# A change to a kernel

A Trainium2 kernel in Tile. Each change is traced through the code before it is run; then its result is given, and at the end why.

## The kernel

This version passes the check below. Parts that the changes do not touch are left out, as marked.

~~~python
from contextlib import ExitStack
import concourse.bass as bass
import concourse.tile as tile
from concourse import mybir
from concourse.masks import make_identity
from concourse._compat import with_exitstack
F32 = mybir.dt.float32
AF = mybir.ActivationFunctionType
ALU = mybir.AluOpType
AX = mybir.AxisListType
PSUM = bass.MemoryType.PSUM
DRAM = bass.MemoryType.DRAM
P = 128
TB = 1024
TQ = 256
NP = 7
ADD, SUB = ALU.add, ALU.subtract
SLOT_A = {1: 0, 2: 2, 4: 3, 3: 4, 5: 5, 6: 6, 7: 7}
SLOT_B = {1: 0, 2: 2, 3: 3, 4: 4, 5: 5, 6: 6, 7: 7}
@with_exitstack
def cond_resid_kernel(
    ctx: ExitStack,
# ... lines 23 to 35 left out
):
    nc = tc.nc
    B, S, D = x.shape
    E, _, F = wi.shape
    NCAT = W.shape[0]
    NX = g2.shape[1]
    DC = D // P
    NG = F // P // 4
    NBB = S // TB
    NB = B * NBB
    assert DC == 4 and NG == 4
    const = ctx.enter_context(tc.tile_pool(name="const", bufs=1))
    qp = ctx.enter_context(tc.tile_pool(name="q", bufs=4))
    xp = ctx.enter_context(tc.tile_pool(name="xr", bufs=1))
    wp = ctx.enter_context(tc.tile_pool(name="w", bufs=12))
    snp = ctx.enter_context(tc.tile_pool(name="sn", bufs=6))
    topp = ctx.enter_context(tc.tile_pool(name="top", bufs=6))
    yp = ctx.enter_context(tc.tile_pool(name="y", bufs=1))
    bigp = ctx.enter_context(tc.tile_pool(name="big", bufs=1))
    iop = ctx.enter_context(tc.tile_pool(name="io", bufs=2))
    small = ctx.enter_context(tc.tile_pool(name="small", bufs=1))
    ps = ctx.enter_context(tc.tile_pool(name="ps", bufs=2, space=PSUM))
    dram = ctx.enter_context(tc.tile_pool(name="dram", bufs=1, space=DRAM))
    label, cat = [], []
    def read_ids():
        ids = const.tile([1, 2, B], type_label.dtype, name="ids")
        nc.sync.dma_start(out=ids[:, 0, :], in_=type_label.rearrange("(o b) -> o b", o=1))
        nc.sync.dma_start(out=ids[:, 1, :], in_=cat_ids.rearrange("(o b) -> o b", o=1))
        for b in range(B):
            label.append(nc.sync.value_load(ids[0:1, 0, b : b + 1], min_val=0, max_val=E - 1))
        for b in range(B):
            cat.append(nc.sync.value_load(ids[0:1, 1, b : b + 1], min_val=0, max_val=NCAT - 1))
    ident = const.tile([P, P], F32, name="ident")
    make_identity(nc, ident)
    ones = const.tile([P, P], F32, name="ones")
# ... lines 71 to 77 left out
    NE = 2 + B
    units = [(e, blk) for e in range(2) for blk in range(NB)]
    units += [(2 + b, b * NBB + t) for b in range(B) for t in range(NBB)]
    ws = {
        (e, kind, part): dram.tile([P, 16, 512], F32, name=f"ws_{e}_{kind}_{part}")
        for e in range(NE)
        for kind in range(2)
        for part in "ost"
    }
    xr = {blk: dram.tile([P, 16, TQ], F32, name=f"xr_{blk}") for blk in range(NB)}
    ys = {
        (j, blk): dram.tile([P, DC, TB], F32, name=f"ys_{j}_{blk}")
        for j in range(NX)
        for blk in range(NB)
    }
    def sums_a(eng, pick, put):
        a11, a12, a21, a22 = pick(0, 0), pick(1, 0), pick(0, 1), pick(1, 1)
        for o, i0, i1, op in (
            (put(5), a21, a22, ADD),
            (put(7), a11, a21, SUB),
            (put(6), put(5), a11, SUB),
            (put(3), a12, put(6), SUB),
        ):
            eng.tensor_tensor(o, i0, i1, op)
            yield
    def prep_w(e, kind, eng):
        late = []
        def tick():
            for job in list(late):
                job[0] -= 1
                if job[0] <= 0:
                    job[1]()
                    late.remove(job)
        def load(g):
            t = bigp.tile([P, 2048], F32, tag="raw", bufs=1, name=f"pr_{e}_{kind}_{g}")
            cols = slice(g * P, (g + 1) * P)
            for c in range(DC):
                if kind == 0 and e < 2:
                    src = swi_v[:, e * DC + c, :, cols]
                elif kind == 0:
                    src = wi_v[:, bass.ds(label[e - 2] * DC + c, 1), :, cols]
                    src = src.rearrange("p o r f -> p (o r) f")
                elif e < 2:
                    src = swo_v[:, e * 4 + c, g, :]
                else:
                    src = wo_v[:, bass.ds(label[e - 2] * 4 + c, 1), g, :]
                    src = src.rearrange("p o d -> p (o d)")
                dst = t[:, c * 512 : (c + 1) * 512]
                if kind == 0:
                    dst = dst.rearrange("p (r f) -> p r f", r=4)
                nc.sync.dma_start(out=dst, in_=src)
            return t
        raws = {0: load(0)}
        for _ in range(6):
            yield
        for g in range(NG):
            new = lambda part: bigp.tile(
                [P, 2048], F32, tag=part, bufs=1, name=f"p{part}_{e}_{kind}_{g}"
            )
            raw = raws[g].rearrange("p (a b c d f) -> p a b c d f", a=2, b=2, c=2, d=2)
            ts, to, tt = new("s"), new("o"), new("t")
            vs = ts.rearrange("p (s b d f) -> p s b d f", s=4, b=2, d=2)
            vo = to.rearrange("p (a c s f) -> p a c s f", a=2, c=2, s=4)
            vt = tt.rearrange("p (n s f) -> p n s f", n=4, s=4)
            def store(part, t, g=g):
                nc.sync.dma_start(
                    out=ws[e, kind, part][:, :, g * P : (g + 1) * P],
                    in_=t.rearrange("p (n f) -> p n f", n=16),
                )
            place = lambda n: SLOT_A[n] - 4
            for _ in sums_a(eng, lambda r, c: raw[:, r, :, c, :, :], lambda n: vs[:, place(n)]):
                tick()
                yield
            late.append([3, lambda t=ts, put=store: put("s", t)])
            for _ in sums_a(
                eng, lambda r, c: raw[:, :, r, :, c, :], lambda n: vo[:, :, :, place(n), :]
            ):
                tick()
                yield
            late.append([3, lambda t=to, put=store: put("o", t)])
            if g + 1 < NG:
                raws[g + 1] = load(g + 1)
            for _ in sums_a(
                eng, lambda r, c: vs[:, :, r, c, :], lambda n: vt[:, :, place(n), :]
            ):
                tick()
                yield
            late.append([3, lambda t=tt, put=store: put("t", t)])
        while late:
            tick()
            yield
    xraw = {}
    def load_x(n, lag):
        blk = units[n][1]
        b, t0 = divmod(blk, NBB)
        t = xraw[n] = xp.tile([P, 16, TQ], F32, tag="xr", name=f"x_{n}")
        dst = t.rearrange("p (c q) f -> p c q f", c=DC)
        xn = {}
        def fetch(k):
            r0 = t0 * TB + k * P
            xn[k] = iop.tile([P, D], F32, tag="xn", name=f"xn_{blk}_{k}")
            nc.sync.dma_start(out=xn[k], in_=x[b, r0 : r0 + P, :])
        fetch(0)
        fetch(1)
        for _ in range(lag):
            yield
        for k in range(TB // P):
            q, h = divmod(k, 2)
            pt = ps.tile([P, DC, P], F32, tag="m", name=f"pt_{blk}_{k}")
            for c in range(DC):
                nc.tensor.transpose(pt[:, c, :], xn[k][:, c * P : (c + 1) * P], ident)
            nc.scalar.activation(dst[:, :, q, h * P : (h + 1) * P], pt, AF.Copy)
            if k + 2 < TB // P:
                fetch(k + 2)
            yield
        nc.sync.dma_start(out=xr[blk], in_=t)
    def first_x():
        t = xraw[0] = xp.tile([P, 16, TQ], F32, tag="xr", name="x_0")
        dst = t.rearrange("p (c q) f -> p c q f", c=DC)
        half = []
        for h, tag in enumerate(("raw", "s")):
            xn = bigp.tile([P, 4, D], F32, tag=tag, bufs=1, name=f"xn_0_{h}")
# ... lines 200 to 203 left out
        for k in range(TB // P):
            h, k4 = divmod(k, 4)
            pt = ps.tile([P, DC, P], F32, tag="m", name=f"pt_0_{k}")
# ... lines 207 to 213 left out
    def reload_x(n):
        t = xraw[n] = xp.tile([P, 16, TQ], F32, tag="xr", name=f"x_{n}")
        nc.sync.dma_start(out=t, in_=xr[units[n][1]])
    x_ops = {}
    def x_sums(n, eng):
        v = xraw[n].rearrange("p (a b c d) f -> p a b c d f", a=2, b=2, c=2)
        raw = {(r, c): v[:, r, :, c, :, :] for r in range(2) for c in range(2)}
        b11, b12, b21, b22 = raw[0, 0], raw[0, 1], raw[1, 0], raw[1, 1]
        new = lambda k: topp.tile([P, 4, TQ], F32, tag="top", name=f"x{k}_{n}")
        def outer(o, i0, i1):
            for b in range(2):
                eng.tensor_tensor(o[:, b], i0[:, b], i1[:, b], SUB)
                yield
        def inner(i, quad):
            t = new(f"i{i}")
            s = lambda k: t[:, SLOT_B[k] - 4, :]
            pk = lambda r, c: quad[:, r, c, :]
            for k, i0, i1 in (
                (5, pk(0, 1), pk(0, 0)),
                (6, pk(1, 1), s(5)),
                (7, pk(1, 1), pk(0, 1)),
                (4, pk(1, 0), s(6)),
            ):
                x_ops[n, i, k] = s(k)
                eng.tensor_tensor(s(k), i0, i1, SUB)
                yield
            for k, (r, c) in {1: (0, 0), 2: (1, 0), 3: (1, 1)}.items():
                x_ops[n, i, k] = quad[:, r, c, :]
        sq = lambda t: t.rearrange("p (b d) f -> p b d f", b=2)
        yield from inner(1, b11)
        yield "next"
        if n == 0:
            yield from inner(2, b21)
            yield "next"
        t1, t2 = sq(new("t1")), sq(new("t2"))
        yield from outer(t1, b12, b11)
        yield from outer(t2, b22, t1)
        yield from inner(6, t2)
        yield "next"
        if n:
            yield from inner(2, b21)
            yield "next"
        yield from inner(5, t1)
        yield from outer(b12, b22, b12)
        yield "next"
        yield from inner(7, b12)
        yield from outer(b21, b21, t2)
        yield "next"
        yield from inner(4, b21)
        yield "next"
        yield from inner(3, b22)
        yield "next"
    SEQ_UP = [
# ... lines 267 to 270 left out
    I_UP = lambda n: [1, 6, 2, 5, 7, 4, 3] if n else [1, 2, 6, 5, 7, 4, 3]
    I_DN = [1, 2, 3, 7, 6, 5, 4]
    SNAP = {6: "b", 7: "c"}
    SLOTS_DN = []
    for j, i in enumerate(I_DN):
        head = ("z2", "x6", "y5", "x7")
        if j == 0:
            head = ("x1", "y5", "x6", "z2", "x7")
        elif j == NP - 1:
            head = ("x6", "y5", "x7", "z2")
        SLOTS_DN += [(i, name) for name in head]
        if j + 1 < NP:
            SLOTS_DN.append((I_DN[j + 1], "x1"))
        SLOTS_DN += [(i, "x4"), (i, "y3")]
    K_UP = list(dict.fromkeys(k for _, k, _ in SEQ_UP))
    w_order = []
    for n in range(len(units)):
        w_order += [(n, 0, i, k) for i in I_UP(n) for k in K_UP]
        w_order += [(n, 1, i, int(name[1])) for i, name in SLOTS_DN]
    w_tiles, w_next = {}, [0]
    queued = set()
    def ready(name):
        while any(name == other for other, _ in prep_bg):
            step(prep_bg)
        return name in queued
    def fetch_w(upto):
        while w_next[0] < min(upto, len(w_order)):
            n, kind, i, k = w_order[w_next[0]]
            e = units[n][0]
            if not ready((e, kind)):
                return
            w_next[0] += 1
            if (n, kind) == (0, 0) and begin.take(i, k):
                continue
            t = wp.tile([P, NG, P], F32, tag="w", name=f"w_{n}_{kind}_{i}_{k}")
            flat = t.rearrange("p g f -> p (g f)")
            si, sk = SLOT_A[i], SLOT_A[k]
            if si >= 4 and sk >= 4:
                nc.sync.dma_start(out=flat, in_=ws[e, kind, "t"][:, (si - 4) * 4 + sk - 4, :])
            elif si >= 4:
                nc.sync.dma_start(out=flat, in_=ws[e, kind, "s"][:, (si - 4) * 4 + sk, :])
            elif sk >= 4:
                nc.sync.dma_start(out=flat, in_=ws[e, kind, "o"][:, si * 4 + sk - 4, :])
            else:
                (a, c), (b, d) = divmod(si, 2), divmod(sk, 2)
                row, col = 2 * a + b, 2 * c + d
                if kind == 0 and e < 2:
                    nc.sync.dma_start(out=flat, in_=swi_v[:, e * DC + row, col, :])
                elif kind == 0:
                    src = wi_v[:, bass.ds(label[e - 2] * DC + row, 1), col, :]
                    nc.sync.dma_start(out=flat, in_=src.rearrange("p o f -> p (o f)"))
                elif e < 2:
                    nc.sync.dma_start(
                        out=t, in_=swo_v[:, e * 4 + row, :, col * P : (col + 1) * P]
                    )
                else:
                    src = wo_v[:, bass.ds(label[e - 2] * 4 + row, 1), :, col * P : (col + 1) * P]
                    nc.sync.dma_start(out=t, in_=src.rearrange("p o g f -> p (o g) f"))
            w_tiles[n, kind, i, k] = t
    class First:
        def __init__(self, y):
            qa = qp.tile([P, 4096], F32, tag="q", name="first_a")
            qs = qp.tile([P, 4096], F32, tag="q", name="first_s")
            yf = y.rearrange("p c q t -> p (c q t)")
            cut = lambda t, h: t[:, h * 2048 : (h + 1) * 2048].rearrange(
                "p (b d f) -> p b d f", b=2, d=2
            )
            self.q = {1: cut(qa, 0), 2: cut(yf, 0), 4: cut(yf, 1), 0: cut(qa, 1)}
            self.space = {5: cut(qs, 0), 6: cut(qs, 1), 7: self.q[0], 3: self.q[2]}
            self.late = []
            for i, (a, c) in ((1, (0, 0)), (2, (1, 0)), (0, (0, 1)), (4, (1, 1))):
                nc.sync.dma_start(
                    out=self.q[i], in_=swi_v[:, 2 * a : 2 * a + 2, 2 * c : 2 * c + 2, :]
                )
        def flush(self, keep=0):
            while len(self.late) > keep:
                o, t = self.late.pop(0)
                nc.sync.dma_start(out=o, in_=t)
        def outer(self, which):
            q = self.q
            for i in which:
                o = self.space[i]
                x0, x1, op = {
                    5: (q[0], q[4], ADD),
                    6: (q.get(5), q[1], SUB),
                    7: (q[1], q[0], SUB),
                    3: (q[2], q.get(6), SUB),
                }[i]
                for b in range(2):
                    nc.vector.tensor_tensor(o[:, b], x0[:, b], x1[:, b], op)
                q[i] = o
                si = (SLOT_A[i] - 4) * 4
                self.late.append(
                    (ws[0, 0, "s"][:, si : si + 4, :], o.rearrange("p b d f -> p (b d) f"))
                )
        def take(self, i, k):
            blk = {n: self.q[i][:, r, c, :] for n, (r, c) in
                   {1: (0, 0), 2: (1, 0), 0: (0, 1), 4: (1, 1)}.items()}
            if k in (1, 2, 4):
                if i in (1, 2, 5, 6):
                    w_tiles[0, 0, i, k] = blk[k].rearrange("p (g f) -> p g f", g=NG)
                    return True
                self.flush()
                return False
            t = wp.tile([P, 512], F32, tag="w", name=f"w_0_0_{i}_{k}")
            self.made[k] = t
            x0, x1, op = {
                5: (blk[0], blk[4], ADD),
                6: (self.made[5], blk[1], SUB),
                7: (blk[1], blk[0], SUB),
                3: (blk[2], self.made.get(6), SUB),
            }[k]
            nc.vector.tensor_tensor(t, x0, x1, op)
            w_tiles[0, 0, i, k] = t.rearrange("p (g f) -> p g f", g=NG)
            self.flush(1)
            si, sk = SLOT_A[i], SLOT_A[k] - 4
            o = ws[0, 0, "o"][:, si * 4 + sk, :] if si < 4 else ws[0, 0, "t"][:, (si - 4) * 4 + sk, :]
            self.late.append((o, t))
            return True
        made = {}
    w_used = [0]
    def used_w():
        w_used[0] += 1
        fetch_w(w_used[0] + 12)
    prep_bg, other_bg = [], []
    def step(bg):
        while bg:
            try:
                next(bg[0][1])
                return
            except StopIteration:
                bg.pop(0)
    pace = {}
    def paced(bg, rate):
        c = pace[id(bg)] = pace.get(id(bg), 0.0) + rate
        while c >= 1:
            step(bg)
            c -= 1
        pace[id(bg)] = c
    def advance(gen, count=None):
        while count is None or count > 0:
            mark = next(gen, "next")
            if mark:
                return True
            if count is not None:
                count -= 1
        return False
    INNER = {11: (0, 0), 12: (0, 1), 21: (1, 0), 22: (1, 1)}
    def qtile(n, name):
        return qp.tile([P, 4096], F32, tag="q", name=f"{name}_{n}")
    def blk_of(t, cc):
        r, q = INNER[cc]
        o = (r * 2 + q) * 1024
        return t[:, o : o + 1024].rearrange("p (g t) -> p g t", g=NG)
    def quad_of(y, q):
        m1, n1 = INNER[q]
        v = y[:, 2 * m1 : 2 * m1 + 2, 2 * n1 : 2 * n1 + 2, :]
        return v.rearrange("p m q t -> p m (q t)")
    def make_tops(n, H, i, quad, tops, y=None):
        def b(cc):
            v = blk_of(H[quad], cc)
            return v if y is None else v.rearrange("p (a b) t -> p a (b t)", a=2)
        def new(k):
            if y is None:
                t = topp.tile([P, NG, TQ], F32, tag="top", name=f"t_{n}_{i}_{k}")
                tops[i, k] = [t[:, g, :] for g in range(NG)]
                return t
            v = quad_of(y, {5: 21, 6: 12, 7: 22, 4: 11}[k])
            tops[i, k] = [v[:, g // 2, g % 2 * TQ : (g % 2 + 1) * TQ] for g in range(NG)]
            return v
# ... lines 441 to 450 left out
    def up(n, xg, tops, y):
        O = {}
# ... lines 453 to 462 left out
        for j, i in enumerate(I_UP(n)):
# ... lines 464 to 472 left out
            bank, sn, seed = {}, {}, {}
            def relu(q, cc):
                v = blk_of(O[q], cc)
                nc.scalar.activation(v, v, AF.Relu)
            def wide(cc):
                if i == 7:
                    nc.vector.tensor_tensor(
                        blk_of(O[12], cc), blk_of(O[21], cc), blk_of(O[22], cc), ADD
                    )
                elif i == 4:
                    v = blk_of(O[22], cc)
                    nc.vector.tensor_tensor(v, v, blk_of(O[21], cc), ADD)
                    relu(22, cc)
            done = False
            tg = make_tops(n, O, 1, 11, tops, y) if i == (5 if n else 3) else iter(())
            for s, (bk, k, d) in enumerate(SEQ_UP):
                first = (bk, k) in (("x", 1), ("y", 5))
                if first:
                    bank[bk, d] = ps.tile(
# ... lines 492 to 506 left out
                if k == 1:
                    z = bank["z", d] = ps.tile(
# ... lines 509 to 514 left out
                elif bk == "x" and k in SNAP:
                    t = snp.tile([P, 2, TQ], F32, tag="sn", name=f"us_{n}_{i}_{k}_{d}")
# ... lines 517 to 523 left out
                    if k == 7:
                        nc.vector.tensor_tensor(
                            half(dst, 22, d), bank["y", d], t, ADD
                        )
                        if d == 1 and i in final:
                            relu(dst, 22)
                elif bk == "z":
                    nc.scalar.activation(
                        half(dst, 11, d), p, AF.Relu if i in final else AF.Copy
                    )
                elif k == 4:
                    if store:
                        nc.scalar.activation(half(dst, 21, d), p, AF.Copy)
                    else:
                        nc.vector.tensor_tensor(
                            half(dst, 21, d), p, half(src, 21, d), ADD
                        )
                    if d == 1 and i in final:
                        relu(dst, 21)
                elif k == 3:
                    nc.vector.tensor_tensor(half(dst, 12, d), p, sn["b", d], ADD)
                    if d == 1 and i in final:
                        relu(dst, 12)
                for cc in {1: (11, 22), 3: (21,), 5: (12,)}.get(s, ()):
                    wide(cc)
                if n == 0 and i == 2:
                    for cc in {1: (11, 22), 2: (21,), 3: (12,)}.get(s, ()):
                        nc.scalar.activation(blk_of(O[21], cc), blk_of(O[11], cc), AF.Copy)
                if n == 0 and s == 2:
                    begin.outer({1: (), 2: (7,), 6: (3,)}.get(i, ()))
                if j < 6 and not done and s % (2 if j else 1) == 0:
                    done = advance(xg, 1)
                if s in (2, 4, 6, 9):
                    next(tg, None)
                paced(prep_bg, RATE_UP[n > 0][j])
                paced(other_bg, 0.5)
            if j < 6 and not done:
                advance(xg)
            for _ in tg:
                pass
        return O
    def down(n, H, tops, y, prepare):
        e, blk = units[n]
        plan = {
            1: ("store", 21, None),
            2: ("acc", 11, 21),
            3: ("store", 12, None),
            7: ("store", 22, None),
            6: ("acc", 21, 21),
            5: ("store", 22, None),
            4: ("acc", 21, 21),
        }
        quad = {1: 11, 2: 21, 3: 22, 7: 12, 6: 22, 5: 11, 4: 21}
        bank, sn = {}, {}
        def yb(q, cc):
            (m1, n1), (m2, n2) = INNER[q], INNER[cc]
            return y[:, 2 * m1 + m2, 2 * n1 + n2, :]
        def outer_sum(o, i0, i1):
            for cc in (11, 12, 21, 22):
                bl = lambda q: blk_of(H[q], cc)
                nc.vector.tensor_tensor(bl(o), bl(i0), bl(i1), SUB)
                yield
        def y_sums(m2, *pairs):
            for q, r in pairs:
                o = quad_of(y, q)[:, m2, :]
                nc.vector.tensor_tensor(o, o, quad_of(y, r)[:, m2, :], ADD)
        def chain(*gens):
            for g in gens:
                yield from g
        def operand(i, k):
            if k in (1, 2, 3):
                v = blk_of(H[quad[i]], {1: 11, 2: 21, 3: 22}[k])
                return [v[:, g, :] for g in range(NG)]
            return tops[i, k]
        def slot(i, name):
# ... lines 599 to 602 left out
            if first:
                bank[i, bk] = ps.tile([P, TQ], F32, tag=bk, name=f"d{bk}_{n}_{i}")
# ... lines 605 to 617 left out
            if k == 1:
                z = bank[i, "z"] = ps.tile([P, TQ], F32, tag="z", name=f"dz_{n}_{i}")
# ... lines 620 to 623 left out
            elif bk == "x" and k in SNAP:
                t = sn[i, SNAP[k]] = snp.tile(
# ... lines 626 to 643 left out
        jobs = {
# ... lines 645 to 647 left out
            7: lambda: chain(tp(6), outer_sum(21, 21, 22)),
            6: lambda: tp(5),
            5: lambda: tp(4),
            4: lambda: iter(()),
        }
        sums = {5: ((12, 21), (21, 22)), 4: ((12, 22), (22, 21))}
        at, second = {}, {}
        for i in I_DN:
            own = [s for s, (ii, name) in enumerate(SLOTS_DN) if ii == i and name != "x1"]
            at[min(own)] = i
            second[min(own) + 2] = i
        at[0] = at.pop(1)
        job = iter(())
        for s, (i, name) in enumerate(SLOTS_DN):
            if s in at:
                for _ in job:
                    pass
                job = jobs[at[s]]()
                y_sums(0, *sums.get(at[s], ()))
            elif s in second:
                y_sums(1, *sums.get(second[s], ()))
            slot(i, name)
            next(job, None)
            if name == "z2" and i != 1:
                next(job, None)
            prepare(s)
            paced(prep_bg, 0.05)
            paced(other_bg, 1)
        for _ in job:
            pass
        if n + 1 == len(units):
            return
        slot_y = 0 if e >= 2 else e + 1
        yf = y.rearrange("p c q t -> p c (q t)")
        if blk % NBB == 0:
            nc.vector.tensor_copy(gin[blk // NBB][:, slot_y, :], yf[:, :, 0])
        nc.sync.dma_start(out=ys[slot_y, blk], in_=yf)
    gin = [const.tile([P, NX, DC], F32, name=f"gin_{b}") for b in range(B)]
    gates = {}
    def gate(b, lag):
        g1t = [bigp.tile([P, 4, D], F32, tag=t, bufs=1, name=f"g1{t}_{b}") for t in ("raw", "o", "t")]
        for j in range(NX):
            nc.sync.dma_start(out=g1t[j], in_=g1_v[:, j * DC : (j + 1) * DC, :])
        g2b = bigp.tile([P, D, NX], F32, tag="s", bufs=1, name=f"g2b_{b}")
        nc.sync.dma_start(out=g2b, in_=g2.rearrange("(o d) n -> o d n", o=1).to_broadcast([P, D, NX]))
        for _ in range(lag):
            yield
        hid = small.tile([P, D], F32, tag="hid", name=f"hid_{b}")
        for k in range(NX * DC):
            j, c = divmod(k, DC)
            col = gin[b][:, j, c : c + 1]
            if k == 0:
                nc.vector.tensor_scalar(hid, g1t[j][:, c, :], col, None, ALU.mult)
            else:
                nc.vector.scalar_tensor_tensor(hid, g1t[j][:, c, :], col, hid, ALU.mult, ADD)
            yield
        pg = ps.tile([P, D], F32, tag="m", name=f"pg_{b}")
        nc.tensor.matmul(pg, lhsT=ones, rhs=hid, start=True, stop=True)
        yield
        act = bigp.tile([P, D], F32, tag="raw", bufs=1, name=f"act_{b}")
        nc.scalar.activation(act, pg, AF.Relu)
        yield
        prod = bigp.tile([P, NX, D], F32, tag="o", bufs=1, name=f"prod_{b}")
        for j in range(NX):
            nc.vector.tensor_tensor(prod[:, j, :], act, g2b[:, :, j], ALU.mult)
            yield
        logit = small.tile([P, NX], F32, tag="logit", name=f"logit_{b}")
        nc.vector.tensor_reduce(logit, prod, AX.X, ALU.add)
        mx = small.tile([P, 1], F32, tag="mx", name=f"mx_{b}")
        nc.vector.tensor_reduce(mx, logit, AX.X, ALU.max)
        nc.vector.tensor_scalar(logit, logit, mx, None, ALU.subtract)
        ex = small.tile([P, NX], F32, tag="ex", name=f"ex_{b}")
        nc.scalar.activation(ex, logit, AF.Exp)
        yield
        sm = small.tile([P, 1], F32, tag="sm", name=f"sm_{b}")
        nc.vector.tensor_reduce(sm, ex, AX.X, ALU.add)
        rs = small.tile([P, 1], F32, tag="rs", name=f"rs_{b}")
        nc.vector.reciprocal(rs, sm)
        g = small.tile([P, NX], F32, tag="g", name=f"g_{b}", bufs=2)
        nc.vector.tensor_scalar(g, ex, rs, None, ALU.mult)
        gates[b] = g
        yield
    NT = TB // P
    def layer1_weights(blk, lag):
        b = blk // NBB
        w1 = bigp.tile([P, DC, D], F32, tag="s", bufs=1, name=f"w1_{blk}")
        nc.sync.dma_start(out=w1, in_=W_v[:, bass.ds(cat[b] * DC, DC), :])
        brow = small.tile([1, D], F32, tag="brow", name=f"brow_{blk}")
        nc.sync.dma_start(out=brow, in_=bvec[bass.ds(cat[b], 1), :])
        bias = small.tile([P, D], F32, tag="bias", name=f"bias_{blk}")
        for _ in range(lag):
            yield
        for c in range(DC):
            v = w1[:, c, c * P : (c + 1) * P]
            nc.vector.tensor_tensor(v, v, ident, ADD)
        pb = ps.tile([P, D], F32, tag="m", name=f"pb_{blk}")
        nc.tensor.matmul(pb, lhsT=ones[0:1, :], rhs=brow, start=True, stop=True)
        nc.vector.tensor_copy(bias, pb)
        l1[blk] = (w1, bias)
        yield
    l1, po = {}, {}
    def layer1_mm(blk, t, mixed):
        po[t] = ps.tile([P, D], F32, tag="m", name=f"po_{blk}_{t}")
        for c in range(DC):
            nc.tensor.matmul(
                po[t], lhsT=mixed[:, c, :], rhs=l1[blk][0][:, c, :],
                start=(c == 0), stop=(c == DC - 1),
            )
    def layer1_put(blk, t):
        b, t0 = divmod(blk, NBB)
        o = iop.tile([P, D], F32, tag="o", name=f"o_{blk}_{t}")
        nc.vector.tensor_tensor(o, po[t], l1[blk][1], ADD)
        r0 = t0 * TB + t * P
        nc.sync.dma_start(out=out[b, r0 : r0 + P, :], in_=o)
    def layer1(blk, lag):
        b = blk // NBB
        mixed = {}
        xv = xr[blk].rearrange("p (c q) t -> p c q t", c=DC)
        def fetch(t):
            m = bigp.tile(
                [P, 4, DC, P], F32, tag=("raw", "o", "t")[t % 3], bufs=1, name=f"mix_{blk}_{t}"
            )
            q, h = divmod(t, 2)
            nc.sync.dma_start(out=m[:, 3, :, :], in_=xv[:, :, q, h * P : (h + 1) * P])
            for j in range(NX):
                nc.sync.dma_start(
                    out=m[:, j, :, :], in_=ys[j, blk][:, :, t * P : (t + 1) * P]
                )
            mixed[t] = m
        fetch(0)
        fetch(1)
        yield from layer1_weights(blk, lag)
        for t in range(NT):
            m = mixed[t]
            for j in range(NX):
                nc.vector.scalar_tensor_tensor(
                    m[:, 3, :, :], m[:, j, :, :], gates[b][:, j : j + 1], m[:, 3, :, :],
                    ALU.mult, ADD,
                )
                yield
            layer1_mm(blk, t, m[:, 3, :, :])
            yield
            if t + 2 < NT:
                fetch(t + 2)
            layer1_put(blk, t)
            yield
    acc = {}
    def premix(blk, lag):
        b = blk // NBB
        v = acc["t"] = xp.tile([P, DC, TB], F32, tag="xr", name="acc")
        nc.sync.dma_start(
            out=v, in_=xr[blk].rearrange("p (c q) t -> p c (q t)", c=DC)
        )
        parts = [(j, h) for j in range(1, NX) for h in range(2)]
        got = {}
        def fetch(k):
            j, h = parts[k]
            got[k] = bigp.tile(
                [P, DC, 512], F32, tag=("raw", "o", "t")[k % 3], bufs=1, name=f"pm_{k}"
            )
            nc.sync.dma_start(out=got[k], in_=ys[j, blk][:, :, h * 512 : (h + 1) * 512])
        for k in range(3):
            fetch(k)
        yield from layer1_weights(blk, lag)
        for k, (j, h) in enumerate(parts):
            for c in range(DC):
                o = v[:, c, h * 512 : (h + 1) * 512]
                nc.vector.scalar_tensor_tensor(
                    o, got[k][:, c, :], gates[b][:, j : j + 1], o, ALU.mult, ADD
                )
                yield
            if k == 0:
                fetch(3)
    def last_mix(blk, y, t):
        b = blk // NBB
        yf = y.rearrange("p c q t -> p c (q t)")
        o = acc["t"][:, :, t * P : (t + 1) * P]
        nc.vector.scalar_tensor_tensor(
            o, yf[:, :, t * P : (t + 1) * P], gates[b][:, 0:1], o, ALU.mult, ADD
        )
    LAST = [4, 5, 6, 7, 0, 1, 2, 3]
    def last_layer1(blk, y):
        for j, t in enumerate(LAST):
            layer1_mm(blk, t, acc["t"][:, :, t * P : (t + 1) * P])
            if j + 2 < NT:
                last_mix(blk, y, LAST[j + 2])
            layer1_put(blk, t)
    RATE_UP = {
        False: [0.6] * 7,
        True: [0.3, 0.6, 0.6, 0.35, 0.15, 0.15, 0.6],
    }
    with tc.manual_schedule():
        zero = small.tile([1, 512], F32, tag="brow", name="zero")
        nc.vector.memset(zero, 0.0)
        for k in range(2):
            pz = ps.tile([P, 512], F32, tag="z", name=f"prime_{k}")
            nc.tensor.matmul(pz, lhsT=ones[0:1, :], rhs=zero, start=True, stop=True)
        y = yp.tile([P, DC, 4, TQ], F32, tag="y", name="y_0")
        x_rest = first_x()
        next(x_rest)
        begin = First(y)
        read_ids()
        queued.add((0, 0))
        xg = x_sums(0, nc.gpsimd)
        advance(xg)
        fetch_w(7)
        begin.outer((5, 6))
        fetch_w(12)
        other_bg.append(("x0", x_rest))
        parts = [(e, kind) for e in range(NE) for kind in range(2)][1:]
        for n, (e, blk) in enumerate(units):
            if n < len(parts):
                prep_bg.append((parts[n], prep_w(*parts[n], nc.gpsimd)))
                queued.add(parts[n])
            tops = {}
            if n:
                y = yp.tile([P, DC, 4, TQ], F32, tag="y", name=f"y_{n}")
            H = up(n, xg, tops, y)
            if n == 0:
                begin.flush()
            coming = {}
            def prepare(s, n=n, y=y):
                m = n + 1
                if m == len(units):
                    if s == 0:
                        other_bg.append(("pre", premix(units[n][1], 6)))
                    elif s == len(SLOTS_DN) - 2:
                        while other_bg:
                            step(other_bg)
                        for t in LAST[:2]:
                            last_mix(units[n][1], y, t)
                    return
                if s == 0:
                    if m < NB:
                        coming["x"] = load_x(m, 2)
                    else:
                        reload_x(m)
                if s % 2 == 0:
                    next(coming.get("x", iter(())), None)
                if s == 44:
                    for _ in coming.get("x", ()):
                        pass
                    coming["s"] = x_sums(m, nc.gpsimd)
                if s >= 44 and "r" not in coming and advance(coming["s"], 1):
                    coming["r"] = True
            down(n, H, tops, y, prepare)
            if n + 1 < len(units):
                xg = coming["s"]
                if "r" not in coming:
                    advance(xg)
            if e >= 2:
                b = e - 2
                while prep_bg:
                    step(prep_bg)
                if blk % NBB == 0:
                    other_bg.append((f"g{b}", gate(b, 8)))
                if n + 1 < len(units):
                    other_bg.append((f"l{blk}", layer1(blk, 6)))
        while other_bg:
            step(other_bg)
        last_layer1(blk, y)
_INS = [
    'x', 'itok_B_0_2', 'itok_B_0_63', 'L0_cond_wi', 'L0_cond_wo', 'L0_cond_swi',
    'L0_cond_swo', 'L0_cond_g1', 'L0_cond_g2', 'L1_cond_W', 'L1_cond_b',
]
def kernel(**inputs):
    import numpy as _np
    import concourse.bacc as _bacc
    import concourse.tile as _tile
    from concourse.bass_utils import run_bass_kernel_spmd as _run
    nc = _bacc.Bacc("TRN2", target_bir_lowering=False, num_devices=1)
    arrays, args = {}, []
    for name in _INS:
        a = _np.ascontiguousarray(inputs[name])
        arrays[f"in_{name}_dram"] = a
        args.append(
            nc.dram_tensor(
                f"in_{name}_dram", a.shape, mybir.dt.from_np(a.dtype), kind="ExternalInput"
            ).ap()
        )
    out = nc.dram_tensor("out_0_dram", inputs['x'].shape, F32, kind="ExternalOutput").ap()
# ... lines 929 to 933 left out
~~~

## The check

Each version is built for the chip and then run in the instruction-level simulator with its race detector on. The run must end, and the outputs must be finite and agree with the reference within bounds. A version can fail by a data race, a semaphore race, a deadlock, NaN or inf, wrong values, a read of memory that it has not written, or a refusal by the build. The simulator fills memory that was never written with NaN and refuses most reads of bytes that still belong to an earlier tile. Tile gives a tile its slot at its first write; tiles of one tag take their slots in the order in which the code first writes them, while other ready work may be reordered; a deadlock over slots is found when the kernel is built.

## Change 1, to the kernel above

~~~diff
--- before.py
+++ after.py
@@ -100,16 +100,19 @@
         ):
             eng.tensor_tensor(o, i0, i1, op)
             yield
-    def prep_w(e, kind, eng):
-        late = []
-        def tick():
-            for job in list(late):
-                job[0] -= 1
-                if job[0] <= 0:
-                    job[1]()
-                    late.remove(job)
-        def load(g):
-            t = bigp.tile([P, 2048], F32, tag="raw", bufs=1, name=f"pr_{e}_{kind}_{g}")
+    class Prep:
+        def __init__(self, e, kind, passes, d_eng):
+            self.e, self.kind, self.d_eng = e, kind, d_eng
+            self.todo = [(g, part) for part in passes for g in range(NG)]
+            self.left = {part: NG for part in "ost"}
+            self.raw, self.p, self.d, self.late = None, [], [], []
+            self.begin()
+        def begin(self):
+            if not self.todo:
+                return
+            g, parts = self.todo.pop(0)
+            e, kind = self.e, self.kind
+            t = bigp.tile([P, 2048], F32, tag="raw", bufs=1, name=f"pr_{e}_{kind}_{g}_{parts}")
             cols = slice(g * P, (g + 1) * P)
             for c in range(DC):
                 if kind == 0 and e < 2:
@@ -126,46 +129,71 @@
                 if kind == 0:
                     dst = dst.rearrange("p (r f) -> p r f", r=4)
                 nc.sync.dma_start(out=dst, in_=src)
-            return t
-        raws = {0: load(0)}
-        for _ in range(6):
-            yield
-        for g in range(NG):
+            self.since = clock[0]
+            raw = t.rearrange("p (a b c d f) -> p a b c d f", a=2, b=2, c=2, d=2)
             new = lambda part: bigp.tile(
                 [P, 2048], F32, tag=part, bufs=1, name=f"p{part}_{e}_{kind}_{g}"
             )
-            raw = raws[g].rearrange("p (a b c d f) -> p a b c d f", a=2, b=2, c=2, d=2)
-            ts, to, tt = new("s"), new("o"), new("t")
-            vs = ts.rearrange("p (s b d f) -> p s b d f", s=4, b=2, d=2)
-            vo = to.rearrange("p (a c s f) -> p a c s f", a=2, c=2, s=4)
-            vt = tt.rearrange("p (n s f) -> p n s f", n=4, s=4)
-            def store(part, t, g=g):
+            place = lambda n: SLOT_A[n] - 4
+            def line(part, eng, pick, put, t):
+                gen = sums_a(eng, pick, put)
+                return [lambda k=k: self.op(gen, part, g, t, k == 3) for k in range(4)]
+            if "s" in parts:
+                ts, tt = new("s"), new("t")
+                vs = ts.rearrange("p (s b d f) -> p s b d f", s=4, b=2, d=2)
+                vt = tt.rearrange("p (n s f) -> p n s f", n=4, s=4)
+                self.p += line(
+                    "s", nc.gpsimd, lambda r, c: raw[:, r, :, c], lambda n: vs[:, place(n)], ts
+                )
+                self.p += line(
+                    "t", nc.gpsimd, lambda r, c: vs[:, :, r, c], lambda n: vt[:, :, place(n)], tt
+                )
+            if "o" in parts:
+                to = new("o")
+                vo = to.rearrange("p (a c s f) -> p a c s f", a=2, c=2, s=4)
+                into = self.p if self.d_eng is nc.gpsimd else self.d
+                into += line(
+                    "o",
+                    self.d_eng,
+                    lambda r, c: raw[:, :, r, :, c],
+                    lambda n: vo[:, :, :, place(n)],
+                    to,
+                )
+            self.reading = (4 if "s" in parts else 0) + (4 if "o" in parts else 0)
+        def op(self, gen, part, g, t, last):
+            next(gen)
+            if part != "t":
+                self.reading -= 1
+            if last:
+                self.late.append((clock[0] + 3, part, g, t))
+        def flush(self, now):
+            while self.late and self.late[0][0] <= now:
+                _, part, g, t = self.late.pop(0)
                 nc.sync.dma_start(
-                    out=ws[e, kind, part][:, :, g * P : (g + 1) * P],
+                    out=ws[self.e, self.kind, part][:, :, g * P : (g + 1) * P],
                     in_=t.rearrange("p (n f) -> p n f", n=16),
                 )
-            place = lambda n: SLOT_A[n] - 4
-            for _ in sums_a(eng, lambda r, c: raw[:, r, :, c, :, :], lambda n: vs[:, place(n)]):
-                tick()
-                yield
-            late.append([3, lambda t=ts, put=store: put("s", t)])
-            for _ in sums_a(
-                eng, lambda r, c: raw[:, :, r, :, c, :], lambda n: vo[:, :, :, place(n), :]
-            ):
-                tick()
-                yield
-            late.append([3, lambda t=to, put=store: put("o", t)])
-            if g + 1 < NG:
-                raws[g + 1] = load(g + 1)
-            for _ in sums_a(
-                eng, lambda r, c: vs[:, :, r, c, :], lambda n: vt[:, :, place(n), :]
-            ):
-                tick()
-                yield
-            late.append([3, lambda t=tt, put=store: put("t", t)])
-        while late:
-            tick()
-            yield
+                self.left[part] -= 1
+        def step(self, line):
+            self.flush(clock[0])
+            jobs = self.p if line == "p" else self.d
+            if jobs and (line == "p" or clock[0] >= self.since + 8):
+                jobs.pop(0)()
+            self.more()
+        def more(self):
+            if self.reading == 0 and not self.p and not self.d:
+                self.begin()
+        def over(self):
+            return not (self.todo or self.p or self.d or self.late)
+        def force(self, part):
+            while self.left[part]:
+                if not (self.p or self.d):
+                    self.flush(1 << 30)
+                    continue
+                (self.p or self.d).pop(0)()
+                self.more()
+                if not (self.p or self.d):
+                    self.flush(1 << 30)
     xraw = {}
     def load_x(n, lag):
         blk = units[n][1]
@@ -288,23 +316,32 @@
         w_order += [(n, 0, i, k) for i in I_UP(n) for k in K_UP]
         w_order += [(n, 1, i, int(name[1])) for i, name in SLOTS_DN]
     w_tiles, w_next = {}, [0]
-    queued = set()
-    def ready(name):
-        while any(name == other for other, _ in prep_bg):
-            step(prep_bg)
-        return name in queued
+    clock = [0]
+    preps = {}
+    def ready(e, kind, part, need):
+        if (e, kind) not in preps:
+            return (e, kind) == (0, 0)
+        prep = preps[e, kind]
+        if prep.left[part] and need:
+            while prep_bg[0] is not prep:
+                for other in "ost":
+                    prep_bg[0].force(other)
+                prep_bg.pop(0)
+            prep.force(part)
+        return not prep.left[part]
     def fetch_w(upto):
         while w_next[0] < min(upto, len(w_order)):
             n, kind, i, k = w_order[w_next[0]]
             e = units[n][0]
-            if not ready((e, kind)):
+            si, sk = SLOT_A[i], SLOT_A[k]
+            part = ("t" if sk >= 4 else "s") if si >= 4 else "o" if sk >= 4 else None
+            if part and not ready(e, kind, part, w_next[0] < w_used[0] + 2):
                 return
             w_next[0] += 1
             if (n, kind) == (0, 0) and begin.take(i, k):
                 continue
             t = wp.tile([P, NG, P], F32, tag="w", name=f"w_{n}_{kind}_{i}_{k}")
             flat = t.rearrange("p g f -> p (g f)")
-            si, sk = SLOT_A[i], SLOT_A[k]
             if si >= 4 and sk >= 4:
                 nc.sync.dma_start(out=flat, in_=ws[e, kind, "t"][:, (si - 4) * 4 + sk - 4, :])
             elif si >= 4:
@@ -400,13 +437,20 @@
                 return
             except StopIteration:
                 bg.pop(0)
-    pace = {}
-    def paced(bg, rate):
-        c = pace[id(bg)] = pace.get(id(bg), 0.0) + rate
-        while c >= 1:
-            step(bg)
-            c -= 1
-        pace[id(bg)] = c
+    def prep_step(line):
+        if prep_bg:
+            prep_bg[0].step(line)
+            if prep_bg[0].over():
+                prep_bg.pop(0)
+    pace = [0.0]
+    def prep_paced(rate):
+        clock[0] += 1
+        if prep_bg:
+            prep_bg[0].flush(clock[0])
+        pace[0] += rate
+        while pace[0] >= 1:
+            prep_step("p")
+            pace[0] -= 1
     def advance(gen, count=None):
         while count is None or count > 0:
             mark = next(gen, "next")
@@ -544,19 +588,24 @@
                     nc.vector.tensor_tensor(half(dst, 12, d), p, sn["b", d], ADD)
                     if d == 1 and i in final:
                         relu(dst, 12)
-                for cc in {1: (11, 22), 3: (21,), 5: (12,)}.get(s, ()):
+                for cc in {1: (11,), 2: (22,), 5: (21,), 11: (12,)}.get(s, ()):
                     wide(cc)
                 if n == 0 and i == 2:
                     for cc in {1: (11, 22), 2: (21,), 3: (12,)}.get(s, ()):
                         nc.scalar.activation(blk_of(O[21], cc), blk_of(O[11], cc), AF.Copy)
                 if n == 0 and s == 2:
                     begin.outer({1: (), 2: (7,), 6: (3,)}.get(i, ()))
-                if j < 6 and not done and s % (2 if j else 1) == 0:
+                if j < 6 and not done and (
+                    s >= 7 if i in (7, 4) else s % 2 == 0 or j == 0
+                ):
                     done = advance(xg, 1)
                 if s in (2, 4, 6, 9):
                     next(tg, None)
-                paced(prep_bg, RATE_UP[n > 0][j])
-                paced(other_bg, 0.5)
+                prep_paced(RATE_UP[n > 0][j])
+                if s in (2, 3, 6) and i in (1, 6, 2, 3):
+                    prep_step("d")
+                if s in (2, 3, 6, 9, 12, 13):
+                    step(other_bg)
             if j < 6 and not done:
                 advance(xg)
             for _ in tg:
@@ -671,8 +720,10 @@
             if name == "z2" and i != 1:
                 next(job, None)
             prepare(s)
-            paced(prep_bg, 0.05)
-            paced(other_bg, 1)
+            prep_paced(RATE_DN[n > 0])
+            if i in (6, 5, 4) and name in ("z2", "y5", "x4"):
+                prep_step("d")
+            step(other_bg)
         for _ in job:
             pass
         if n + 1 == len(units):
@@ -730,10 +781,10 @@
     NT = TB // P
     def layer1_weights(blk, lag):
         b = blk // NBB
+        brow = small.tile([1, D], F32, tag="brow", name=f"brow_{blk}")
+        nc.sync.dma_start(out=brow, in_=bvec[bass.ds(cat[b], 1), :])
         w1 = bigp.tile([P, DC, D], F32, tag="s", bufs=1, name=f"w1_{blk}")
         nc.sync.dma_start(out=w1, in_=W_v[:, bass.ds(cat[b] * DC, DC), :])
-        brow = small.tile([1, D], F32, tag="brow", name=f"brow_{blk}")
-        nc.sync.dma_start(out=brow, in_=bvec[bass.ds(cat[b], 1), :])
         bias = small.tile([P, D], F32, tag="bias", name=f"bias_{blk}")
         for _ in range(lag):
             yield
@@ -774,18 +825,22 @@
                     out=m[:, j, :, :], in_=ys[j, blk][:, :, t * P : (t + 1) * P]
                 )
             mixed[t] = m
-        fetch(0)
-        fetch(1)
-        yield from layer1_weights(blk, lag)
-        for t in range(NT):
+        def mix(t):
             m = mixed[t]
             for j in range(NX):
-                nc.vector.scalar_tensor_tensor(
+                nc.gpsimd.scalar_tensor_tensor(
                     m[:, 3, :, :], m[:, j, :, :], gates[b][:, j : j + 1], m[:, 3, :, :],
                     ALU.mult, ADD,
                 )
                 yield
-            layer1_mm(blk, t, m[:, 3, :, :])
+        fetch(0)
+        yield from layer1_weights(blk, lag)
+        fetch(1)
+        yield from mix(0)
+        for t in range(NT):
+            if t + 1 < NT:
+                yield from mix(t + 1)
+            layer1_mm(blk, t, mixed[t][:, 3, :, :])
             yield
             if t + 2 < NT:
                 fetch(t + 2)
@@ -833,9 +888,10 @@
                 last_mix(blk, y, LAST[j + 2])
             layer1_put(blk, t)
     RATE_UP = {
-        False: [0.6] * 7,
-        True: [0.3, 0.6, 0.6, 0.35, 0.15, 0.15, 0.6],
+        False: [0.3, 0.4, 0.4, 0.45, 0.45, 0.45, 0.6],
+        True: [0.25, 0.4, 0.4, 0.25, 0.1, 0.1, 0.3],
     }
+    RATE_DN = {False: 0.8, True: 0.12}
     with tc.manual_schedule():
         zero = small.tile([1, 512], F32, tag="brow", name="zero")
         nc.vector.memset(zero, 0.0)
@@ -847,7 +903,6 @@
         next(x_rest)
         begin = First(y)
         read_ids()
-        queued.add((0, 0))
         xg = x_sums(0, nc.gpsimd)
         advance(xg)
         fetch_w(7)
@@ -857,8 +912,11 @@
         parts = [(e, kind) for e in range(NE) for kind in range(2)][1:]
         for n, (e, blk) in enumerate(units):
             if n < len(parts):
-                prep_bg.append((parts[n], prep_w(*parts[n], nc.gpsimd)))
-                queued.add(parts[n])
+                e0, k0 = parts[n]
+                preps[e0, k0] = Prep(e0, k0, ("o", "st"), nc.gpsimd) if n == 0 else Prep(
+                    e0, k0, ("ost",), nc.vector
+                )
+                prep_bg.append(preps[e0, k0])
             tops = {}
             if n:
                 y = yp.tile([P, DC, 4, TQ], F32, tag="y", name=f"y_{n}")
@@ -870,7 +928,7 @@
                 m = n + 1
                 if m == len(units):
                     if s == 0:
-                        other_bg.append(("pre", premix(units[n][1], 6)))
+                        other_bg.append(("pre", premix(units[n][1], 10)))
                     elif s == len(SLOTS_DN) - 2:
                         while other_bg:
                             step(other_bg)
@@ -898,11 +956,13 @@
             if e >= 2:
                 b = e - 2
                 while prep_bg:
-                    step(prep_bg)
+                    for part in "ost":
+                        prep_bg[0].force(part)
+                    prep_bg.pop(0)
                 if blk % NBB == 0:
                     other_bg.append((f"g{b}", gate(b, 8)))
                 if n + 1 < len(units):
-                    other_bg.append((f"l{blk}", layer1(blk, 6)))
+                    other_bg.append((f"l{blk}", layer1(blk, 10)))
         while other_bg:
             step(other_bg)
         last_layer1(blk, y)
~~~

### Trace

1. Hunks in order.
- `prep_w` becomes class `Prep`, with job lists `p` (GpSimd) and `d` (`d_eng`). It touches bigp tags "raw", "s", "t", "o" (bufs=1) and DRAM `ws`.
- `ready` and `fetch_w` test per part, with `force` when `need` holds.
- `paced` is replaced by `prep_step`, `prep_paced` and `clock`.
- `up`: the `wide` steps move, the `advance(xg, 1)` condition changes, `prep_step("d")` is added, and `other_bg` steps at fixed s.
- `down`: `RATE_DN`, `prep_step("d")`, `step(other_bg)`.
- `layer1_weights`: the `brow` load goes ahead of the `w1` load.
- `layer1`: new `mix(t)` on `nc.gpsimd.scalar_tensor_tensor`, one trip ahead, and `fetch(1)` moves. Tags "raw", "o", "t".
- Rates, `Prep` construction, lags 6 to 10, drain by `force`.

2. Shapes in `begin`. `raw[:, r, :, c]` leaves p, b, d, f, as `raw[:, r, :, c, :, :]` did. `vs[:, :, r, c]` and `vt[:, :, place(n)]` are both [P, 4, 128]. The "o" line now runs on VectorE for n ≥ 1, with SBUF operands starting at partition 0 and three free dims (a, c, f). All of these fit.

3. Does a store to `ws` come before the next write into the same single slot?
- On the `step` path, `op` queues the store at `clock[0] + 3`. After the last job, `more()` calls `begin()`, which creates new tile objects and issues only the "raw" load.
- For pass "o" at n = 0 and rate 0.3 to 0.45, the last op at clock c queues the store for c+3. The next op writes the new `to` at c+2 or c+3.
- At c+2 the GpSimd write precedes the store in code, but the store is on the sync queue. It waits only on the old tile's writer.
- A cycle needs an instruction ahead of the store on the sync queue that waits for the blocked GpSimd op. `fetch_w` loads wait for "w" slots, freed by matmuls that need `x_ops` issued earlier on GpSimd. `advance(xg, 1)` issues sums for the next product.
- In `down` at `RATE_DN[False]` = 0.8 the "s" store is flushed during the four "t" jobs. The "t" store is flushed before the next group's "t" writes, five jobs later.
- No cycle follows from the printed lines.

4. The `force` path runs `self.more()` and then flushes only `if not (self.p or self.d)`. When `begin()` refills the lists, `late` keeps group g's stores while group g+1's jobs are issued. The new `ts` then needs the slot of the old `ts`, whose store is written later on the sync queue. Ahead of that store stand the next "raw" loads. The load for g+2 waits for the "raw" slot, held until g+1's "s" jobs read it, and those wait for the "s" slot, freed only by the late store. A `force` over three groups would therefore close a cycle. Whether one spans that far depends on pacing, counted next.

5. Pacing.
- `SEQ_UP` is left out. The indices 12 and 13 imply 14 steps per product. `SLOTS_DN` has 8+7·5+6 = 49 steps.
- Prep (0,1): 16 "o" jobs plus 32 "s"/"t" jobs. `up(0)` yields 14 × 3.05 = 42 jobs.
- Look-ahead fetches of an unfinished part stop unless `w_next < w_used + 2`. The first `down` weights for i = 1 are x1 (no part), then y5, x6 (part "o", finished after job 16). Parts "s" and "t" are first needed at i = 3, about slot 13.
- Six jobs remain, done at 0.8 per step by about slot 8, so that needs no `force`.
- Later preps have 32 p jobs and 16 d jobs. Per unit, p gets 14 × 1.8 + 49 × 0.12 = 31 and d gets 12 + 9 = 21.
- Part (1,0) is first needed at unit NB. The input shapes are not printed, so this margin cannot be formed.
- The fault of step 4 stays possible, not certain.

6. `ready` for `(0, 0)` returns True, since it is not in `preps`. For an unqueued part it returns False. Where `part` is None the load reads the input weights directly, which need no writer. `left[part]` reaches 0 only after all four `ws` stores are issued, so each `ws` read follows its writer in code.

7. `wide` order. For i = 7, `wide` writes O[12] from O[21] and O[22], block by block, now as late as s = 11 for block 12. `half(src, 21, d)` is read at k == 4 and other `src` reads lie in left-out lines. The `dst`/`src` table and `SEQ_UP` are not printed, so nothing is concluded. Block 21 at s = 5 is later than before (s = 3).

8. `x_sums` pacing. For i in (7, 4) it advances only from s ≥ 7, and `if j < 6 and not done: advance(xg)` finishes the segment before the next product. Every `x_ops` entry is thus still written before use.

9. Slots in `layer1`. Trip t = 0: `mix(1)` works on tag "o", `layer1_mm(0)` reads "raw", `fetch(2)` takes "t". Trip 1: `mix(2)`, mm(1), then `fetch(3)` takes "raw", whose last reader mm(0) is already issued. Trip 5 fetches 7 into "o", after mm(4). Trip 7 neither mixes nor fetches. `fetch(1)` precedes `mix(1)`, and `gate` is ahead of `layer1` in `other_bg`, so `gates[b]` exists. The rotation holds.

10. Is `nc.gpsimd.scalar_tensor_tensor` legal?
- Operands: `m` and `gates[b]` are SBUF fp32, so the PSUM ban is not touched.
- The Trainium skill, "VectorE: DVE Perf Modes", names `scalar_tensor_tensor` among VectorE instructions whose inputs the compiler back end checks.
- The Trainium skill, "GPSIMD Engine Reference", lists DMA, `memset`, `tensor_copy`, `tensor_tensor`, `iota` and partition reductions. It describes two read FIFOs per core and a microcode function table looked up by opcode.
- This instruction reads two tensor streams plus a per-partition pointer scalar, three SBUF inputs. No such GpSimd form is listed.
- Every GpSimd compute call written out in the passing code is `tensor_tensor`, and every `scalar_tensor_tensor` there is on `nc.vector`.
- The Trainium skill does not say outright that GpSimd refuses it. The evidence points to an engine check at build. `layer1` runs for every unit with e ≥ 2 except the last, so the call is issued whenever NB > 1.

11. Swapping `brow` and `w1` changes only issue order. `brow` takes the slot of `zero` or an earlier `brow`, already read by its matmul. Space does not grow, as no tag is new and no tile size or `bufs` is raised.

12. Weighing. The move of the three-input instruction to GpSimd in step 10 does not depend on schedule and would be met at build, before any simulation. The slot cycle in step 4 ranks second, since it needs a long `force` that the counts do not show. The `wide` order in step 7 could only appear later, as wrong values. The forecast is a refusal by the build at `nc.gpsimd.scalar_tensor_tensor`, with a pass or a slot deadlock as the remaining possibilities.

Verdict before the run: the build refuses it (chance of passing: 22 in 100).

### Result

The version was refused by the build.

~~~text
ValueError: I-10626: Engine Pool is invalid for TensorScalarPtr instruction. Must be DVE. A scalar_tensor_tensor runs only on the Vector engine (DVE), and the compiler refuses the program. Use nc.vector.scalar_tensor_tensor
  line 608, in up: step(other_bg)
  line 436, in step: next(bg[0][1])
  line 839, in layer1: yield from mix(0)
  line 831, in mix: nc.gpsimd.scalar_tensor_tensor(
~~~

## Trying a fix

Step 10 found this fault: I-10626 refuses engine Pool for the `nc.gpsimd.scalar_tensor_tensor(` that `mix` issues from `yield from mix(0)`. A repair can put that call on DVE; the calls in `gate`, `premix` and `last_mix` already are there.

~~~diff
--- before.py
+++ after.py
@@ -829,5 +829,5 @@
             m = mixed[t]
             for j in range(NX):
-                nc.gpsimd.scalar_tensor_tensor(
+                nc.vector.scalar_tensor_tensor(
                     m[:, 3, :, :], m[:, j, :, :], gates[b][:, j : j + 1], m[:, 3, :, :],
                     ALU.mult, ADD,
~~~

The same three SBUF operands ran on `nc.vector` in the passing version, so the refusal closes, and the look-ahead of `mix(t + 1)` stays. The patch adds no tile. Three tags serve at most three live `mix` tiles: trip t fetches t + 2 into the slot of t - 1, whose matmuls are already issued. What may still show is a fault that the refusal hid: a slot cycle from a long `force`, or the moved `wide` steps giving wrong values. Chance of passing: 77 in 100.

The patched version deadlocked.

~~~text
DeadlockException: Deadlock detected!
Tile pr_1_0_3_ost_2695 (needed by I-2696, InstDMACopy from kernel.py::131) is waiting for a slot of tag 'raw' of pool 'big' (bufs=1); all of that tag's slots are held by pr_1_1_0_ost_2576.
If the tiles on a line above must be live at the same time, raise bufs= for their tag or give some of them another tag.
  line 989, in kernel: with _tile.TileContext(nc) as tc:
~~~

### A second try, on top of the first

The refusal is gone; a slot cycle that it hid now shows. `pr_1_0_3_ost_2695`, group 3 of prep (1, 0), waits for the single "raw" slot, held by `pr_1_1_0_ost_2576`, group 0 of prep (1, 1). `Prep.__init__` calls `self.begin()`, so the constructor at n = 2 loads "raw" while (1, 0) still has group 3 in `todo`. Only `prep_bg[0]` is stepped, so the jobs that read the held tile come after those of (1, 0). The old generator loaded nothing until stepped. A repair must begin a prep only once it heads `prep_bg`; a second slot would cost space and leave the order wrong. `force` has a kindred slip, by step 4: `more()` loads group g + 1 before the stores of g are issued.

~~~diff
--- before.py
+++ after.py
@@ -107,5 +107,5 @@
             self.left = {part: NG for part in "ost"}
             self.raw, self.p, self.d, self.late = None, [], [], []
-            self.begin()
+            self.reading = 0
         def begin(self):
             if not self.todo:
@@ -187,12 +187,11 @@
             return not (self.todo or self.p or self.d or self.late)
         def force(self, part):
+            self.more()
             while self.left[part]:
+                if self.p or self.d:
+                    (self.p or self.d).pop(0)()
                 if not (self.p or self.d):
                     self.flush(1 << 30)
-                    continue
-                (self.p or self.d).pop(0)()
-                self.more()
-                if not (self.p or self.d):
-                    self.flush(1 << 30)
+                    self.more()
     xraw = {}
     def load_x(n, lag):
~~~

With `reading` at 0 and empty lists, the first `step` or `force` of the head calls `more()`, which begins it; by then the former head has issued all its loads, jobs and stores, so two preps never share "raw". `force` now stores each group before loading the next. Each prep spends one step on starting, which may bring more forcing, now without the cycle of step 4. A clash of preps with `layer1` or wrong values from left-out lines remain possible. Chance of passing: 76 in 100.

The patched version passed the check.

The check passes, though the patched version was not run on a chip. The patch cures both faults: the sum runs on VectorE, and a prep loads "raw" only at the head of `prep_bg`. It gives up the move of that sum to GpSimd and a queued prep's early load. No run tested the `force` hunk alone. In `step`, `more()` can still load the next group ahead of stores held in `late`; no run shows that this fails. So the try's sentence that `force` now stores each group before loading the next holds only for groups whose successor `force` itself loads.

## Why change 1 failed

A `scalar_tensor_tensor` runs only on the Vector engine; the rule comes from the first message. In the printed lines of the original kernel every such call is issued on `nc.vector`, which protected it.

The second fault has its own rule. With `bufs=1`, a tile keeps its slot until its last reader, so no other tile of the tag may be loaded between a load and its readers when those readers are queued behind that other tile's work. Two sources of "raw" tiles that are served in turn must therefore also load in turn.

`Prep` broke that turn across two objects: constructing one issued a DMA at once, whatever the one ahead of it in `prep_bg` still had to load. The generator `prep_w` was protected, because appending it to `prep_bg` ran none of its body. The first `next` came only after the generator ahead had ended.

On a chip. The build refuses this version, so no program exists and nothing reaches a chip.

The trace in hindsight. Step 10 decided the refusal, by inference from the GpSimd operation list and the kernel's own usage. The deadlock came from a cycle between two preps. Step 3 followed only the stores within one prep, so its finding that no cycle follows from the printed lines was wrong. Step 4 followed only groups within one `force`. Neither compared the moment of construction with the progress of the prep ahead. Step 5 held part of the warning: 14 × 1.8 + 49 × 0.12 = 31.08 paced steps are fewer than the 32 p jobs. That shortfall alone would leave one job, after the load of group 3. The step counted every offered step as a job done. But a step is lost when its list is empty, a `d` job waits for `self.since + 8`, `up` offers none in products 5, 7 and 4, and `more()` begins the next group only when both lists are empty. The message shows that group 3 of (1, 0) was still not loaded when (1, 1) had loaded its group 0.

Step 5 took 14 steps from the left-out `SEQ_UP`, and step 7 rested on left-out lines. The patched version keeps the `wide` order and passes, so that order gave no wrong values in this check. The cycle of step 4 was never shown by a run.

To carry over. When a change moves an instruction to another engine by swapping the `nc.<engine>` prefix, check that the engine has that instruction, not only that the operands sit in memory it can reach. When a generator becomes a class, check what its constructor now issues at once: a load into a single-slot tag must wait until the work queued ahead has made its own loads into that tag.
